# Per-parity batch counts for the attention semaphore waits, passed as arguments through the ScalarE and TensorE attention loops

A Trainium2 kernel in raw Bass, reviewed for correctness before it was run.

## The reference

~~~python
import numpy as np
import jax
import jax.numpy as jnp
def _softmax(x, axis=-1):
    return jax.nn.softmax(x, axis=axis)
def _gelu(x):
    return jax.nn.gelu(x, approximate=True)
def _silu(x):
    return jax.nn.silu(x)
def _sigmoid(x):
    return jax.nn.sigmoid(x)
def _layernorm(x, axis=-1, eps=1e-05):
    m = jnp.mean(x, axis=axis, keepdims=True)
    v = jnp.var(x, axis=axis, keepdims=True)
    return (x - m) / jnp.sqrt(v + eps)
def _scatter_add(tgt, idx, src, axis=0):
    return tgt.at[idx].add(src)
def _segment_sum(src, seg, n):
    return jax.ops.segment_sum(src, seg, n)
kernel_name = 'mk_seq_postln_d1_jaxref_r8_224473'
def setup_inputs(seed: int=0):
    np.random.seed(seed)
    _w = jnp.asarray
    def _L0_attn_setup():
        import jax, jax.numpy as jnp
        import numpy as np
        B, S, D = (2, 256, 128)
        H = 16
        HD = D // H
        FORESIGHT = -1000000000.0
        key = jax.random.key(seed)
        ks = jax.random.split(key, 8)
        s = 0.02
        return {'x': jax.random.normal(ks[0], (B, S, D), dtype=jnp.float32), 'Wq': jax.random.normal(ks[1], (D, H * HD), dtype=jnp.float32) * s, 'bq': jax.random.normal(ks[2], (H * HD,), dtype=jnp.float32) * s, 'Wk': jax.random.normal(ks[3], (D, H * HD), dtype=jnp.float32) * s, 'Wv': jax.random.normal(ks[4], (D, H * HD), dtype=jnp.float32) * s, 'Wo': jax.random.normal(ks[5], (H * HD, D), dtype=jnp.float32) * s, 'bo': jax.random.normal(ks[6], (D,), dtype=jnp.float32) * s}
    _L0_attn_in = _L0_attn_setup()
    def _L0_ffn_setup():
        import jax, jax.numpy as jnp
        import numpy as np
        H, I, E, NS, C = (128, 128, 6, 2, 2)
        TOPK = 2
        TEMP = 1.0
        EPS = 1e-06
        key = jax.random.key(seed)
        ks = jax.random.split(key, 20)
        sd = 0.02
        inp = {'x': jax.random.normal(ks[0], (4, 256, H), jnp.float32), 'router_W': jax.random.normal(ks[1], (C, H, E), jnp.float32) * sd, 'router_b': jax.random.normal(ks[2], (C, E), jnp.float32) * sd, 'gate_bias': jax.random.normal(ks[3], (C, E), jnp.float32) * sd, 'exp_Wup': jax.random.normal(ks[4], (E, H, I), jnp.float32) * sd, 'exp_bup': jnp.zeros((E, I), jnp.float32), 'exp_Wg': jax.random.normal(ks[5], (E, I, I), jnp.float32) * sd, 'exp_bg': jnp.zeros((E, I), jnp.float32), 'exp_Wdown': jax.random.normal(ks[6], (E, I, H), jnp.float32) * sd, 'exp_bdown': jnp.zeros((E, H), jnp.float32), 'share_Wup': jax.random.normal(ks[7], (H, NS * I), jnp.float32) * sd, 'share_bup': jnp.zeros((NS * I,), jnp.float32), 'share_Wg': jax.random.normal(ks[8], (I, I), jnp.float32) * sd, 'share_bg': jnp.zeros((I,), jnp.float32), 'share_Wdown': jax.random.normal(ks[9], (I, H), jnp.float32) * sd, 'share_bdown': jnp.zeros((H,), jnp.float32), 'norm_w': jnp.ones((C, H), jnp.float32)}
        return inp
    _L0_ffn_in = _L0_ffn_setup()
    _d = {'L0_attn_x': _L0_attn_in['x'], 'L0_attn_Wq': _L0_attn_in['Wq'], 'L0_attn_bq': _L0_attn_in['bq'], 'L0_attn_Wk': _L0_attn_in['Wk'], 'L0_attn_Wv': _L0_attn_in['Wv'], 'L0_attn_Wo': _L0_attn_in['Wo'], 'L0_attn_bo': _L0_attn_in['bo'], 'L0_ffn_router_W': _L0_ffn_in['router_W'], 'L0_ffn_router_b': _L0_ffn_in['router_b'], 'L0_ffn_gate_bias': _L0_ffn_in['gate_bias'], 'L0_ffn_exp_Wup': _L0_ffn_in['exp_Wup'], 'L0_ffn_exp_bup': _L0_ffn_in['exp_bup'], 'L0_ffn_exp_Wg': _L0_ffn_in['exp_Wg'], 'L0_ffn_exp_bg': _L0_ffn_in['exp_bg'], 'L0_ffn_exp_Wdown': _L0_ffn_in['exp_Wdown'], 'L0_ffn_exp_bdown': _L0_ffn_in['exp_bdown'], 'L0_ffn_share_Wup': _L0_ffn_in['share_Wup'], 'L0_ffn_share_bup': _L0_ffn_in['share_bup'], 'L0_ffn_share_Wg': _L0_ffn_in['share_Wg'], 'L0_ffn_share_bg': _L0_ffn_in['share_bg'], 'L0_ffn_share_Wdown': _L0_ffn_in['share_Wdown'], 'L0_ffn_share_bdown': _L0_ffn_in['share_bdown'], 'L0_ffn_norm_w': _L0_ffn_in['norm_w']}
    _x0 = _d['L0_attn_x']
    _d['L0_attn_x'] = jax.random.normal(jax.random.fold_in(jax.random.key(seed), 1), (8, 256, 128), dtype=_x0.dtype)
    del _x0
    return _d
def reference(L0_attn_x, L0_attn_Wq, L0_attn_bq, L0_attn_Wk, L0_attn_Wv, L0_attn_Wo, L0_attn_bo, L0_ffn_router_W, L0_ffn_router_b, L0_ffn_gate_bias, L0_ffn_exp_Wup, L0_ffn_exp_bup, L0_ffn_exp_Wg, L0_ffn_exp_bg, L0_ffn_exp_Wdown, L0_ffn_exp_bdown, L0_ffn_share_Wup, L0_ffn_share_bup, L0_ffn_share_Wg, L0_ffn_share_bg, L0_ffn_share_Wdown, L0_ffn_share_bdown, L0_ffn_norm_w):
    def _L0_attn_ref(x, Wq, bq, Wk, Wv, Wo, bo):
        import jax, jax.numpy as jnp
        import numpy as np
        B, S, D = (2, 256, 128)
        H = 16
        HD = D // H
        FORESIGHT = -1000000000.0
        b, s, _ = x.shape
        q = (x @ Wq + bq).reshape(b, s, H, HD).transpose(0, 2, 1, 3)
        k = (x @ Wk).reshape(b, s, H, HD).transpose(0, 2, 1, 3)
        v = (x @ Wv).reshape(b, s, H, HD).transpose(0, 2, 1, 3)
        scores = jnp.einsum('bhqd,bhkd->bhqk', q, k) / jnp.sqrt(jnp.float32(HD))
        slopes = 2.0 ** (-8.0 * jnp.arange(1, H + 1, dtype=jnp.float32) / H)
        positions = jnp.arange(s, dtype=jnp.float32)
        scores = scores - slopes[None, :, None, None] * positions[None, None, None, :]
        causal = jnp.tril(jnp.ones((s, s), dtype=bool))
        scores = jnp.where(causal[None, None, :, :], scores, FORESIGHT)
        attn = jax.nn.softmax(scores, axis=-1)
        out = jnp.einsum('bhqk,bhkd->bhqd', attn, v)
        out = out.transpose(0, 2, 1, 3).reshape(b, s, H * HD)
        return out @ Wo + bo
    def _L0_ffn_ref(x, router_W, router_b, gate_bias, exp_Wup, exp_bup, exp_Wg, exp_bg, exp_Wdown, exp_bdown, share_Wup, share_bup, share_Wg, share_bg, share_Wdown, share_bdown, norm_w):
        import jax, jax.numpy as jnp
        import numpy as np
        H, I, E, NS, C = (128, 128, 6, 2, 2)
        TOPK = 2
        TEMP = 1.0
        EPS = 1e-06
        B, S, Hd = x.shape
        xf = x.reshape(-1, Hd)
        for j in range(C):
            residual = xf
            gate = (xf @ router_W[j] + router_b[j]) / TEMP
            biased = gate + gate_bias[j]
            _, ids = jax.lax.top_k(biased, TOPK)
            sel = (ids[:, :, None] == jnp.arange(E)[None, None, :]).any(axis=1)
            weights = jax.nn.softmax(jnp.where(sel, gate, -jnp.inf), axis=-1)
            h = jnp.einsum('nh,ehi->eni', xf, exp_Wup) + exp_bup[:, None, :]
            h = jax.nn.silu(jnp.einsum('eni,eij->enj', h, exp_Wg) + exp_bg[:, None, :]) * h
            eo = jnp.einsum('eni,eih->enh', h, exp_Wdown) + exp_bdown[:, None, :]
            combined = jnp.einsum('ne,enh->nh', weights, eo)
            s = (xf @ share_Wup + share_bup).reshape(-1, NS, I)
            s = jax.nn.silu(s @ share_Wg + share_bg) * s
            share_out = (s @ share_Wdown + share_bdown).sum(axis=1)
            z = combined + share_out
            y = residual + z
            y = y * jax.lax.rsqrt(jnp.mean(y * y, axis=-1, keepdims=True) + EPS) * norm_w[j]
            xf = y
        return xf.reshape(B, S, Hd)
    x = L0_attn_x
    x = _layernorm(x + _L0_attn_ref(x, L0_attn_Wq, L0_attn_bq, L0_attn_Wk, L0_attn_Wv, L0_attn_Wo, L0_attn_bo), axis=-1)
    x = _layernorm(x + _L0_ffn_ref(x, L0_ffn_router_W, L0_ffn_router_b, L0_ffn_gate_bias, L0_ffn_exp_Wup, L0_ffn_exp_bup, L0_ffn_exp_Wg, L0_ffn_exp_bg, L0_ffn_exp_Wdown, L0_ffn_exp_bdown, L0_ffn_share_Wup, L0_ffn_share_bup, L0_ffn_share_Wg, L0_ffn_share_bg, L0_ffn_share_Wdown, L0_ffn_share_bdown, L0_ffn_norm_w), axis=-1)
    return x
_drawn_inputs = setup_inputs
def setup_inputs(seed=0):
    import zlib
    import numpy as np
    out = dict(_drawn_inputs(seed))
    spreads = {'L0_ffn_exp_bup': (0.0, 0.8),
     'L0_ffn_exp_bg': (0.0, 0.8),
     'L0_ffn_exp_bdown': (0.0, 0.298),
     'L0_ffn_share_bup': (0.0, 0.8),
     'L0_ffn_share_bg': (0.0, 0.8),
     'L0_ffn_share_bdown': (0.0, 0.313),
     'L0_ffn_norm_w': (1.0, 0.2)}
    factors = {'L0_attn_Wq': 8.0,
     'L0_attn_bq': 8.0,
     'L0_attn_Wk': 8.0,
     'L0_attn_Wv': 3.725,
     'L0_attn_Wo': 3.662,
     'L0_ffn_router_b': 5.162,
     'L0_ffn_gate_bias': 4.395,
     'L0_ffn_exp_Wup': 8.0,
     'L0_ffn_exp_Wg': 8.0,
     'L0_ffn_exp_Wdown': 8.0,
     'L0_ffn_share_Wup': 8.0,
     'L0_ffn_share_Wg': 8.0,
     'L0_ffn_share_Wdown': 8.0}
    for name, (base, spread) in spreads.items():
        noise = np.random.default_rng([zlib.crc32(name.encode()), seed]).standard_normal(out[name].shape)
        drawn = base * np.exp(spread * noise) if base else spread * noise
        out[name] = jnp.asarray(drawn.astype(out[name].dtype))
    for name, factor in factors.items():
        out[name] = (out[name] * factor).astype(out[name].dtype)
    return out
~~~

## The kernel before

This version passed the check below.

Parts that the change does not touch are left out, as marked.

~~~python
from contextlib import ExitStack
import concourse.bass as bass
from concourse import mybir
F32 = mybir.dt.float32
F32R = mybir.dt.float32r
BF16 = mybir.dt.bfloat16
ALU = mybir.AluOpType
ACT = mybir.ActivationFunctionType
AX = mybir.AxisListType
P = 128
B, S, D = 8, 256, 128
H, HD = 16, 8
TB = S // P
NT = B * TB
GT = 4
NG = NT // GT
GW = GT * P
U = 4
HU = H // U
NBANK = 3 * U
ROWS_QK = 3 * HD
ROWS_MAX = 96
ROWS_EXP = 128
QSCALE = float(HD) ** -0.5
LN_EPS = 1e-5
C, E, TOPK = 2, 6, 2
NS = 2
N = E + NS
FF_EPS = 1e-6
ROUTER_STEPS = 14
PREP_T, PREP_G, PREP_W = 1, 3, 6
def program(nc, x, Wq, bq, Wk, Wv, Wo, bo, router_W, router_b, gate_bias, exp_Wup, exp_bup, exp_Wg, exp_bg,
# ... lines 33 to 35 left out
    with ctx:
        def sb(name, shape, dt=F32):
            return ctx.enter_context(nc.sbuf_tensor(name, shape, dt))
        def sem(name):
            return ctx.enter_context(nc.semaphore(name))
        banks = ctx.enter_context(nc.psum_tensor("banks", [P, 8, 512], F32))
# ... lines 42 to 80 left out
        unit_rows_r = sb("unit_rows_r", [2 * E, E, P], F32R)
        before = sb("before", [P, E * E])
        rout_w = sb("rout_w", [P, C, E])
        rout_hi = sb("rout_hi", [P, C, E], F32R)
# ... lines 85 to 89 left out
        def sba(name, shape, dt=F32):
            return attention.enter_context(nc.sbuf_tensor(name, shape, dt))
# ... lines 92 to 141 left out
        q_rows = nc.dram_tensor("q_rows", [3, HD * H, B * S], F32, kind="Internal").ap()
        const_rows = nc.dram_tensor("const_rows", [4 + 2 * H, H, S], F32, kind="Internal").ap()
        k_rows = nc.dram_tensor("k_rows", [3, HD * H, B * S], F32, kind="Internal").ap()
# ... lines 145 to 164 left out
        rows_out = [sem(f"rows_out{g}") for g in range(NG)]
        st_in = [[sem(f"st_in{p}{u}") for u in range(U)] for p in range(2)]
        s_done = sem("s_done")
        max_done = sem("max_done")
# ... lines 169 to 171 left out
        mT_copied = sem("mT_copied")
        m_in = [[sem(f"m_in{p}{u}") for u in range(U)] for p in range(2)]
        st_done = sem("st_done")
        exp_done = sem("exp_done")
# ... lines 176 to 217 left out
        up_done = sem("up_done")
        wb_done = sem("wb_done")
        silu_done = sem("silu_done")
        hid_done = sem("hid_done")
        hidw_done = sem("hidw_done")
        hsum_done = sem("hsum_done")
        down_done = sem("down_done")
        ysum_done = sem("ysum_done")
        ssq_done = sem("ssq_done")
        ms_done = sem("ms_done")
        rms_done = sem("rms_done")
        y_done = sem("y_done")
        xend_done = sem("xend_done")
        bn2_done = sem("bn2_done")
        mv2_done = sem("mv2_done")
        var2_done = sem("var2_done")
        rstd2_done = sem("rstd2_done")
        o_ready = sem("o_ready")
        def wait(eng, s, value):
            if not isinstance(value, int) or value > 0:
                eng.wait_ge(s, value)
        from_1 = {"pe": (oT_done, onT_done, proj_done, av_done, down_done),
                  "dve": (res1_done, norm_done, x1_done, hid_done, ms_done, bn2_done, var2_done, hidw_done, ysum_done, flo_done),
                  "act": (silu_done, wT_copied),
                  "pool": (rstd1_done, hsum_done, xend_done)}
        def wait_from_1(eng, s, value):
            if not isinstance(value, int) or value > 0:
                eng.wait_ge(s, value + 1)
        def start_from_1(eng, name):
            for s in from_1[name]:
                eng.sem_inc(s, 1)
        def batches_of(b, p):
            return (b - p) // 2 + 1 if isinstance(b, int) else (b + (2 - p)) // 2
        max_bank = [banks[:, 0, :], banks[:, 1, :]]
        exp_bank0 = banks[:, 2:4, :].rearrange("p a c -> p (a c)")
        exp_bank1 = banks[:, 4, :]
        av_bank = [banks[:, 5, 0:S], banks[:, 6, 0:S]]
        misc = banks[:, 7, :]
        gate_bank, up_bank, wb_bank, fT_bank = (banks[:, n, :] for n in range(4))
        rout_bank, wT_bank = banks[:, 4, 0:GT * E], banks[0:2 * E, 5, :]
        down_bank = [banks[:, 6, :], banks[:, 7, :]]
        def steps_of(pair):
            return [(4 * pair + n, n % 2, n // 2) for n in range(4)]
        block = ctx.enter_context(nc.Block())
        @block.sync
        def _(sp):
            x_tiles = x.rearrange("b (u p) d -> p (b u) d", p=P)
            for g in range(NG):
                sp.dma_start(x_sb[:, GT * g:GT * g + GT, :], x_tiles[:, GT * g:GT * g + GT, :]).then_inc(x_loaded[g], 16)
            sp.dma_start(bo_all[:], bo.rearrange("(o d) -> o d", o=1).broadcast_to((P, D))).then_inc(c_loaded, 16)
            sp.dma_start(wo[:], Wo).then_inc(c_loaded, 16)
            sp.dma_start(up_w[:, 0:E, :], exp_Wup.rearrange("e h i -> h e i")).then_inc(fw_in, 16)
            sp.dma_start(up_w[:, E:N, :], share_Wup.rearrange("h (s i) -> h s i", s=NS)).then_inc(fw_in, 16)
            sp.dma_start(gate_w[:, 0:E, :], exp_Wg.rearrange("e h i -> h e i")).then_inc(fw_in, 16)
            sp.dma_start(gate_w[:, E, :], share_Wg).then_inc(fw_in, 16)
            sp.dma_start(down_w[:, 0:E, :], exp_Wdown.rearrange("e h i -> h e i")).then_inc(fw_in, 16)
            sp.dma_start(down_w[:, E, :], share_Wdown).then_inc(fw_in, 16)
            for n in range(2):
                sp.dma_start(down_b[E * n:E * n + E, :], exp_bdown).then_inc(fw_in, 16)
            sp.dma_start(down_b[2 * E:2 * E + 1, :], share_bdown.rearrange("(o d) -> o d", o=1)).then_inc(fw_in, 16)
            sp.dma_start(b_rows[0:E, :], exp_bup).then_inc(fw_in, 16)
            sp.dma_start(b_rows[E:2 * E, :], exp_bg).then_inc(fw_in, 16)
            sp.dma_start(b_rows[2 * E:2 * E + NS, :], share_bup.rearrange("(s d) -> s d", s=NS)).then_inc(fw_in, 16)
            sp.dma_start(b_rows[2 * E + NS:2 * E + NS + 1, :], share_bg.rearrange("(o d) -> o d", o=1)).then_inc(fw_in, 16)
            sp.dma_start(unit_rows[:], unit_c).then_inc(fw_in, 16)
            sp.dma_start(before[:], before_c).then_inc(fw_in, 16)
            sp.dma_start(rout_w[:], router_W.rearrange("c h e -> h c e")).then_inc(fw_in, 16)
            for dst, src in ((rout_b, router_b), (rout_gb, gate_bias), (norm_all, norm_w)):
# ... lines 286 to 292 left out
            def stacks_in(b, p, u):
                for dst, src in ((q_st, q_rows), (k_st, k_rows)):
                    sp.dma_start(dst[p][0:24, HU * u:HU * (u + 1), :].bitcast(F32),
                                 src[:, :, bass.ds(b * S, S)].rearrange("n (d h) t -> (n d) h t", h=H)[:, HU * u:HU * (u + 1), :]
                                 ).then_inc(st_in[p][u], 16)
            rows_to_dram(0)
            sp.wait_ge(rows_out[0], 96)
# ... lines 300 to 320 left out
        def _(pool):
# ... lines 322 to 342 left out
            def causal_select(n, r, half):
                pool.wait_ge(exp_done, 2 * n + half + 1)
                wait(pool, step_done, 2 * n + half)
                pool.tensor_tensor(step[:, 1:2], step[:, 0:1], step[:, 0:1], ALU.mult).then_inc(step_done, 1)
                v = probs[r][:, half * HU * S:half * HU * S + HU * (P if half else S)].rearrange("p (h q) -> p h q", h=HU)[:, :, 0:P]
                pool.affine_select(out=v, in_=v, compare_op=ALU.is_ge, fill=0.0, base=0,
                                   pattern=[[0, HU], [1, P]], channel_multiplier=-1).then_inc(sel_done, 1)
            def rstd(b):
                pool.wait_ge(var1_done, b + 1)
                pool.tensor_tensor(rstd1[:], var1[:], minus_half[:, 0:TB], ALU.pow).then_inc(rstd1_done, 1)
            def batch(b, p, first, last):
                for u in range(U):
                    for half in range(2):
                        causal_select(4 * b + u, u % 2, half)
                    if u == 1 and not last:
                        stage_v(b + 1, 1 - p)
                if not first:
                    rstd(b - 1)
            pool.wait_ge(v_copied, 1)
            stage_v(0, 0)
            pool.wait_ge(v_copied, NG)
            batch(0, 0, True, False)
            with pool.Fori(0, B // 2 - 1) as pair:
                batch(2 * pair + 1, 1, False, False)
                batch(2 * pair + 2, 0, False, False)
            batch(B - 1, 1, False, True)
            rstd(B - 1)
            def stage_x(group, q):
# ... lines 371 to 398 left out
        def _(act):
# ... lines 400 to 409 left out
            for g in range(NG):
                act.wait_ge(xT_done, g + 1)
                wait(act, qkv_done, 3 * (g - 1))
                act.copy(xT_hi[:, g % 2, :], banks[:, g % 2, :]).then_inc(xhi_done, 1)
                if g >= 2:
# ... lines 415 to 419 left out
                act.wait_ge(qkv_done, 3 * g + 3)
                act.copy(v_sb[:, GT * g:GT * g + GT, :].rearrange("p t d -> p (t d)"), banks[:, 4, :]).then_inc(v_copied, 1)
                if g == 0:
                    act.wait_ge(const_copied, 16)
                    act.wait_ge(st_zero, 4)
                    for p in range(2):
                        act.dma_start(k_st[p][24:26, :, :].bitcast(F32), const_rows[0:2]).then_inc(const_in, 16)
                        act.dma_start(q_st[p][24:26, :, :].bitcast(F32), const_rows[2:4]).then_inc(const_in, 16)
                        act.dma_start(k_st[p][ROWS_MAX:ROWS_EXP, :, :].bitcast(F32), const_rows[4:4 + 2 * H]).then_inc(const_in, 16)
            for half in range(2):
                act.wait_ge(upT_done, half + 1)
                act.copy(up_t[:, 4 * half:4 * half + 4, :].rearrange("p n i -> p (n i)"), banks[:, 5 + half, :]).then_inc(upT_copied, 1)
            act.wait_ge(bcol_done, 1)
            act.copy(b_cols[:], banks[:, 7, 0:2 * E + NS + 1]).then_inc(bcol_copied, 1)
            act.wait_ge(fw_in, 16 * 19)
            act.copy(up_hi[:], up_w[:]).then_inc(fw_hi, 1)
            for half in range(2):
                act.wait_ge(wg_made, half + 1)
                act.copy(gate_hi[:, 4 * half:4 * half + 4, :].rearrange("p n i -> p (n i)"), banks[:, 5 + half, :]).then_inc(fw_hi, 1)
            def exps(n, r):
                for half, bank, lo, w in ((0, exp_bank0, 0, HU * S), (1, exp_bank1, HU * S, HU * P)):
                    act.wait_ge(st_done, 2 * n + half + 1)
                    if not half:
                        wait_from_1(act, av_done, n - 1)
                    act.activation(probs[r][:, lo:lo + w], bank, ACT.Exp).then_inc(exp_done, 1)
            def copy_av(b, p, u):
                n = 4 * b + u
                wait_from_1(act, av_done, n + 1)
                if u == 0:
                    wait_from_1(act, oT_done, 2 * (b - 1))
                act.copy(o_t[p][:, u, :], av_bank[u % 2]).then_inc(ot_copied, 1)
            def m_rows_in(b, p):
                act.wait_ge(mT_done, b + 1)
                for u in range(U):
                    wait(act, m_in[1 - p][u], 16 * batches_of(b - 1, 1 - p))
                act.copy(m_rows[:], misc[0:2 * H, 0:S]).then_inc(mT_copied, 1)
                act.wait_ge(mT_copied, b + 1)
                wait(act, st_done, 8 * (b - 1))
                for u in range(U):
                    act.dma_start(q_st[p][ROWS_MAX:ROWS_EXP, HU * u:HU * (u + 1), :].bitcast(F32),
                                  m_rows[:].bitcast(F32).rearrange("r (o t) -> r o t", o=1).broadcast_to((2 * H, HU, S))).then_inc(m_in[p][u], 16)
            def batch(b, p, first, last):
                if not first:
                    copy_av(b - 1, 1 - p, 3)
                exps(4 * b, 0)
                exps(4 * b + 1, 1)
                copy_av(b, p, 0)
                exps(4 * b + 2, 0)
                if not first:
                    copy_onT(b - 1)
                copy_av(b, p, 1)
                exps(4 * b + 3, 1)
                copy_av(b, p, 2)
                if not last:
                    m_rows_in(b + 1, 1 - p)
            def copy_onT(b):
                wait_from_1(act, onT_done, b + 1)
                wait_from_1(act, proj_done, b)
                act.copy(o_norm_t[:], misc[:, 0:S]).then_inc(onT_copied, 1)
            m_rows_in(0, 0)
            batch(0, 0, True, False)
            with act.Fori(0, B // 2 - 1) as pair:
                batch(2 * pair + 1, 1, False, False)
                batch(2 * pair + 2, 0, False, False)
            batch(B - 1, 1, False, True)
            copy_av(B - 1, 1, 3)
            copy_onT(B - 1)
            def high_part(s, q):
                act.wait_ge(fT_done, s + 1)
                act.copy(f_hi[q][:], fT_bank).then_inc(fhi_done, 1)
            def router_tanh(s):
                act.wait_ge(rt, ROUTER_STEPS * s + ROUTER_STEPS - 3)
                act.activation(g_tanh[:], g_diff[:], ACT.Tanh).then_inc(tanh_done, 1)
            def weights_t(s, q):
                act.wait_ge(wT_done, s + 1)
                act.copy(w_t[q][0:2 * E, :], wT_bank).then_inc(wT_copied, 1)
            def squares_of(s, q):
                wait_from_1(act, ysum_done, s + 1)
                wait_from_1(act, ms_done, s)
                for t in range(GT):
                    last = act.activation(squares[:, t, :], y_sum[q][:, t, :], ACT.Square, accum_out=ssq[:, t:t + 1])
                last.then_inc(ssq_done, 1)
            act.wait_ge(xin_ready, 1)
            high_part(0, 0)
            router_tanh(0)
            act.wait_ge(wt_ready, 2)
            weights_t(0, 0)
            with act.Fori(0, NG // 2) as pair:
                for s, q, rnd in steps_of(pair):
                    for e in range(N):
                        act.wait_ge(gate_done, N * s + e + 1)
                        wait_from_1(act, hid_done, N * s + max(e - 1, 0))
                        act.activation(silu[e % 2][:], gate_bank, ACT.Silu, bias=gate_b[:, e:e + 1]).then_inc(silu_done, 1)
                        if e == PREP_T:
                            high_part(s + 1, 1 - q)
                        if e == PREP_G:
# ... lines 516 to 520 left out
        def _(dve):
# ... lines 522 to 531 left out
            def cols(w, n):
                return w if n == 2 else w.rearrange("p (h d) -> p d h", h=H)
            def as_cols(w, n):
                return w if n == 2 else w.rearrange("p (d h) -> p d h", h=H)
            for n in range(3):
                src = wqs[:] if n == 0 else w_in[:, n, :]
                dve.tensor_copy(as_cols(w_hi[:, n, :], n), cols(src, n)).then_inc(w_split, 1)
                dve.wait_ge(w_split, 2 * n + 1)
# ... lines 540 to 565 left out
            def maxima(b, k):
                u, part = divmod(k, 3)
                dve.wait_ge(s_done, NBANK * b + k + 1)
                if k == 0:
                    wait(dve, m_lo, b)
                if part == 0:
                    dst, heads = m_neg[:, 0, HU * u:HU * u + HU], HU
                else:
                    h0 = HU * u + 2 * (part - 1)
                    dst, heads = m_neg[:, 1, h0:h0 + 2], 2
                dve.tensor_reduce(dst, max_bank[k % 2].rearrange("p (h k) -> p h k", h=heads), AX.X, ALU.max, negate=True).then_inc(max_done, 1)
            def split_m(b):
                dve.wait_ge(max_done, NBANK * (b + 1))
                wait(dve, mT_done, b)
                dve.tensor_copy(m_split[:, :, 0:H], m_neg[:]).then_inc(m_hi, 1)
                dve.wait_ge(m_hi, b + 1)
# ... lines 582 to 609 left out
            def layernorm(b):
# ... lines 611 to 613 left out
                last.then_inc(x1_done, 1)
            def batch(b, first, last):
                for k in range(NBANK):
                    if not last:
                        maxima(b + 1, k)
                    if k in (3, 6) and not first:
                        normalise(b - 1, k // 4)
                if not first:
                    residual(b - 1)
                if not last:
                    split_m(b + 1)
                if not first:
                    moments(b - 1)
                    layernorm(b - 1)
# ... lines 628 to 630 left out
            split_m(0)
            batch(0, True, False)
            with dve.Fori(1, B - 1) as b:
                batch(b, False, False)
            batch(B - 1, False, True)
            normalise(B - 1, 0)
            normalise(B - 1, 1)
# ... lines 638 to 643 left out
            def over_tiles(row):
                return row.rearrange("p (o e) -> p o e", o=1).broadcast_to((P, GT, E))
            def route(s, rnd):
                n = [0]
# ... lines 648 to 662 left out
                flat = ties[:].rearrange("p t e f -> p t (e f)")
                done(dve.tensor_tensor(flat, flat, before[:].rearrange("p (o n) -> p o n", o=1).broadcast_to((P, GT, E * E)), ALU.mult))
                ready()
                done(dve.tensor_tensor(beats[:], beats[:], ties[:], ALU.add))
# ... lines 667 to 684 left out
            def unit(s, e):
                up_b = b_cols[:, e:e + 1] if e < E else b_cols[:, E + e:E + e + 1]
                wait_from_1(dve, silu_done, N * s + e + 1)
                dve.wait_ge(up_done, N * s + e + 1)
                if e >= E:
                    wait_from_1(dve, hsum_done, s)
                    dve.scalar_tensor_tensor(out=hid_s[e - E][:], in0=up_bank, scalar=up_b, in1=silu[e % 2][:], op0=ALU.add, op1=ALU.mult).then_inc(hid_done, 1)
                    return
                dve.scalar_tensor_tensor(out=hid[e % 2][:], in0=up_bank, scalar=up_b, in1=silu[e % 2][:], op0=ALU.add, op1=ALU.mult).then_inc(hid_done, 1)
                wait_from_1(dve, hid_done, N * s + e + 1)
# ... lines 695 to 697 left out
            def add_residual(s, q, rnd):
                wait_from_1(dve, down_done, (E + 1) * (s + 1))
                src = x_in[q] if rnd == 0 else y_out[q]
                dve.tensor_tensor(y_sum[q][:].rearrange("p t d -> p (t d)"), down_bank[q], src[:].rearrange("p t d -> p (t d)"), ALU.add).then_inc(ysum_done, 1)
            def mean_square(s):
                dve.wait_ge(ssq_done, s + 1)
                dve.tensor_scalar(ms[:], ssq[:], 1.0 / D, FF_EPS, ALU.mult, ALU.add).then_inc(ms_done, 1)
            def rms_norm(s, q, rnd):
                dve.wait_ge(rms_done, s + 1)
                dst = y_out[q] if rnd == 0 else y_end[q]
                for t in range(GT):
                    last = dve.scalar_tensor_tensor(out=dst[:, t, :], in0=y_sum[q][:, t, :], scalar=rms_inv[:, t:t + 1], in1=norm_all[:, rnd, :], op0=ALU.mult, op1=ALU.mult)
# ... lines 710 to 730 left out
            with dve.Fori(0, NG // 2) as pair:
                for s, q, rnd in steps_of(pair):
                    next_rnd = rnd if q == 0 else 1 - rnd
                    for e in range(N):
                        unit(s, e)
# ... lines 736 to 748 left out
        def _(pe):
            start_from_1(pe, "pe")
            pe.wait_ge(c_loaded, 16 * 5)
            pe.wait_ge(ones_ready, 3)
            pe.wait_ge(bq_cols, 1)
            pe.matmul(banks[:, 7, 0:1], bq_perm[:], scale_one[:]).then_inc(bq_made, 1)
            pe.wait_ge(bq_ready, 1)
            pe.wait_ge(w_split, 6)
            PASSES = ((w_hi, xT_hi), (w_hi, xT_lo), (w_lo, xT_hi))
            def transpose_x(g):
                pe.wait_ge(x_loaded[g], 16)
                wait(pe, xlo_done, g - 1)
                for t in range(GT):
                    last = pe.transpose(banks[:, g % 2, P * t:P * t + P], x_sb[:, GT * g + t, :], ident[:])
                last.then_inc(xT_done, 1)
            transpose_x(0)
            for g in range(NG):
                if g + 1 < NG:
                    transpose_x(g + 1)
                pe.wait_ge(xhi_done, g + 1)
                pe.wait_ge(xlo_done, g + 1)
                for n in range(2):
                    wait(pe, qkl_done, 2 * (g - 1) + n + 1)
                    for k, (w, xt) in enumerate(PASSES):
                        last = pe.matmul(banks[:, 2 + n, :], w[:, n, :], xt[:, g % 2, :], start=(k == 0), stop=(k == 2))
                    last.then_inc(qkv_done, 1)
                wait(pe, v_copied, g)
                for t in range(GT):
                    for k, (w, xt) in enumerate(PASSES):
                        last = pe.matmul(banks[:, 4, P * t:P * t + P], xt[:, g % 2, P * t:P * t + P], w[:, 2, :], start=(k == 0), stop=(k == 2))
                last.then_inc(qkv_done, 1)
            def scores_for_max(b, p, k):
                u, part = divmod(k, 3)
                if part == 0:
                    pe.wait_ge(st_in[p][u], 32 * batches_of(b, p))
                wait(pe, max_done, NBANK * b + k - 1)
                bank = max_bank[k % 2]
                if part == 0:
                    heads, width, keys, q0 = HU, P, P, 0
                else:
                    heads, width, keys, q0 = 2, S, S, P
                pe.matmul(bank.rearrange("p (h k) -> p h k", h=heads)[:, :, width - P:width], ident_bf[:], causal_bf[:, 0:heads, :],
                          start=True, stop=False, skip_group_check=True)
                for j in range(heads):
                    h = HU * u + 2 * max(part - 1, 0) + j
                    last = pe.matmul(bank[:, width * j:width * (j + 1)], q_st[p][0:ROWS_MAX, h, q0:q0 + P], k_st[p][0:ROWS_MAX, h, 0:keys],
                                     start=False, stop=True, skip_group_check=True)
                last.then_inc(s_done, 1)
            def scores_for_exp(b, p, u):
                n = 4 * b + u
                pe.wait_ge(m_in[p][u], 16 * batches_of(b, p))
                wait(pe, exp_done, 2 * n - 1)
                for j in range(HU):
                    h = HU * u + j
                    last = pe.matmul(exp_bank0[:, S * j:S * j + S], k_st[p][0:ROWS_EXP, h, 0:P], q_st[p][0:ROWS_EXP, h, :])
                last.then_inc(st_done, 1)
                wait(pe, exp_done, 2 * n)
                for j in range(HU):
                    h = HU * u + j
                    last = pe.matmul(exp_bank1[:, P * j:P * j + P], k_st[p][0:ROWS_EXP, h, P:S], q_st[p][0:ROWS_EXP, h, P:S])
                last.then_inc(st_done, 1)
            def product_with_v(b, p, u):
                n = 4 * b + u
                r = u % 2
                if u == 0:
                    pe.wait_ge(v_ready, b + 1)
                wait(pe, ot_copied, n - 1)
                pe.wait_ge(sel_done, 2 * n + 1)
                for j in range(HU):
                    pe.matmul(av_bank[r][32 * j:32 * j + 32, :], v_st[p][:, 0, HU * u + j, :], probs[r][:, S * j:S * j + S],
                              start=True, stop=False, skip_group_check=True, tile_position=(0, 32 * j))
                pe.wait_ge(sel_done, 2 * n + 2)
                for j in range(HU):
                    last = pe.matmul(av_bank[r][32 * j:32 * j + 32, P:S], v_st[p][:, 1, HU * u + j, :], probs[r][:, HU * S + P * j:HU * S + P * j + P],
                                     start=False, stop=True, skip_group_check=True, tile_position=(0, 32 * j))
                last.then_inc(av_done, 1)
            def transpose_m(b):
                pe.wait_ge(m_lo, b + 1)
                wait_from_1(pe, res1_done, b - 1)
                for t in range(TB):
                    last = pe.transpose(misc[0:2 * H, P * t:P * t + P], m_split[:, t, :].bitcast(F32), ident[:])
                last.then_inc(mT_done, 1)
            def transpose_o(b, p, t):
                if t == 0:
                    pe.wait_ge(ot_copied, 4 * (b + 1))
                    pe.wait_ge(mT_copied, min(b + 2, B) if isinstance(b, int) else b + 2)
                    wait_from_1(pe, res1_done, b)
                else:
                    wait_from_1(pe, norm_done, 2 * b + 1)
                for u in range(U):
                    last = pe.transpose(misc[:, P * u:P * u + P], o_t[p][:, u, P * t:P * t + P], ident[:])
                last.then_inc(oT_done, 1)
            def transpose_norm(b):
                wait_from_1(pe, norm_done, 2 * b + 2)
                for t in range(TB):
                    last = pe.transpose(misc[:, P * t:P * t + P], o_norm[:, t, :], ident[:])
                last.then_inc(onT_done, 1)
            def project(b):
                pe.wait_ge(onT_copied, b + 1)
                for t in range(TB):
                    last = pe.matmul(misc[:, P * t:P * t + P], o_norm_t[:, P * t:P * t + P], wo[:])
                last.then_inc(proj_done, 1)
            def batch(b, p, first, last):
                def maxima(*ks):
                    if not last:
                        for k in ks:
                            scores_for_max(b + 1, 1 - p, k)
                maxima(0, 1)
                scores_for_exp(b, p, 0)
                maxima(2)
                if not first:
                    transpose_o(b - 1, 1 - p, 0)
                maxima(3, 4)
                scores_for_exp(b, p, 1)
                maxima(5)
                if not first:
                    transpose_o(b - 1, 1 - p, 1)
                product_with_v(b, p, 0)
                maxima(6, 7)
                scores_for_exp(b, p, 2)
                if not first:
                    transpose_norm(b - 1)
                maxima(8, 9)
                product_with_v(b, p, 1)
                maxima(10)
                if not first:
                    project(b - 1)
                maxima(11)
                scores_for_exp(b, p, 3)
                product_with_v(b, p, 2)
                if not last:
                    transpose_m(b + 1)
                product_with_v(b, p, 3)
            pe.wait_ge(fw_in, 16 * 19)
            for half in range(2):
                for n in range(4):
                    last = pe.transpose(banks[:, 5 + half, P * n:P * n + P], up_w[:, 4 * half + n, :], ident[:])
                last.then_inc(upT_done, 1)
            pe.transpose(banks[:, 7, 0:2 * E + NS + 1], b_rows[:], ident[0:2 * E + NS + 1, 0:2 * E + NS + 1]).then_inc(bcol_done, 1)
            for half in range(2):
                pe.wait_ge(upT_copied, half + 1)
                for n in range(4):
                    e = 4 * half + n
                    last = pe.matmul(banks[:, 5 + half, P * n:P * n + P], up_t[:, e, :], gate_w[:, min(e, E), :])
                last.then_inc(wg_made, 1)
            pe.wait_ge(bcol_copied, 1)
            for e in range(N):
                col = e if e < E else E + e
                last = pe.matmul(banks[:, 7, e:e + 1], gate_w[:, min(e, E), :], b_cols[:, col:col + 1])
            last.then_inc(bg_made, 1)
            pe.wait_ge(fw_lo, 3)
            pe.wait_ge(gb_ready, 2)
            pe.wait_ge(rw_split, 3)
            pe.wait_ge(const_in, 16 * 6)
            pe.wait_ge(xlo_done, NG)
            pe.wait_ge(qkl_done, 2 * NG)
            pe.wait_ge(v_copied, NG)
            for k in range(NBANK):
                scores_for_max(0, 0, k)
            transpose_m(0)
            batch(0, 0, True, False)
            with pe.Fori(0, B // 2 - 1) as pair:
                batch(2 * pair + 1, 1, False, False)
                batch(2 * pair + 2, 0, False, False)
            batch(B - 1, 1, False, True)
            transpose_o(B - 1, 1, 0)
            transpose_o(B - 1, 1, 1)
            transpose_norm(B - 1)
            project(B - 1)
            def three_passes(bank, w_h, w_l, q, done):
                for k, (w, f) in enumerate(((w_h, f_hi), (w_h, f_lo), (w_l, f_hi))):
                    last = pe.matmul(bank, w, f[q][:], start=(k == 0), stop=(k == 2))
                last.then_inc(done, 1)
            def transposes(s, q, src, produced, count):
                pe.wait_ge(produced, count)
                wait_from_1(pe, flo_done, s)
                for t in range(GT):
                    last = pe.transpose(fT_bank[:, P * t:P * t + P], src[:, t, :], ident[:])
                last.then_inc(fT_done, 1)
            def gates(s, q, rnd):
                pe.wait_ge(fhi_done, s + 1)
                wait_from_1(pe, flo_done, s + 1)
                for t in range(GT):
                    for k, (f, w) in enumerate(((f_hi, rout_hi), (f_hi, rout_lo), (f_lo, rout_hi))):
                        last = pe.matmul(rout_bank[:, E * t:E * t + E], f[q][:, P * t:P * t + P], w[:, rnd, :], start=(k == 0), stop=(k == 2))
                last.then_inc(gates_done, 1)
            def weights_t(s):
                pe.wait_ge(rt, ROUTER_STEPS * (s + 1))
                wait_from_1(pe, wT_copied, s)
                for t in range(GT):
                    last = pe.transpose(wT_bank[:, P * t:P * t + P], w_tok_s[:, t, :].bitcast(F32), ident[:])
                last.then_inc(wT_done, 1)
            def down(s, q, tile, w, first, last_one):
                for t in range(GT):
                    last = pe.matmul(down_bank[q][:, P * t:P * t + P], tile[:, P * t:P * t + P], w, start=(first and t == 0), stop=last_one, skip_group_check=True)
                return last
            wait_from_1(pe, res1_done, B)
            pe.wait_ge(exp_done, 8 * B)
# ... lines 947 to 950 left out
            with pe.Fori(0, NG // 2) as pair:
                for s, q, rnd in steps_of(pair):
                    next_rnd = rnd if q == 0 else 1 - rnd
                    def down_unit(e):
                        if e < E:
                            wait_from_1(pe, hidw_done, E * s + e + 1)
                            down(s, q, hid_w[e % 2], down_w[:, e, :], False, False).then_inc(down_done, 1)
                        elif e == N - 1:
                            wait_from_1(pe, hsum_done, s + 1)
                            down(s, q, hid_sum, down_w[:, E, :], False, True).then_inc(down_done, 1)
                    for e in range(N):
                        wait_from_1(pe, silu_done, N * s + e)
# ... lines 963 to 970 left out
                        if e == 0:
                            wait_from_1(pe, ysum_done, s - 1 if q or rnd else s)
                            down(s, q, w_t[q].bitcast(F32), down_b[:], True, False)
                        else:
                            down_unit(e - 1)
                        if e == PREP_T:
                            if rnd == 0 and q == 0:
                                transposes(s + 1, 1, x_in[1], xin_ready, 2 * pair + 2)
                            elif rnd == C - 1 and q == 1:
                                transposes(s + 1, 0, x_in[0], xin_ready, 2 * pair + 3)
                            else:
                                transposes(s + 1, 1 - q, y_out[1 - q], y_done, s)
                        if e == PREP_G:
# ... lines 984 to 987 left out
_INS = ['L0_attn_x', 'L0_attn_Wq', 'L0_attn_bq', 'L0_attn_Wk', 'L0_attn_Wv', 'L0_attn_Wo', 'L0_attn_bo',
# ... lines 989 to 991 left out
def constants():
# ... lines 993 to 1003 left out
    for e in range(E):
        unit[:, e, e, :] = 1
    before = np.zeros((P, E, E), np.float32)
    before[:] = np.arange(E)[None, :] < np.arange(E)[:, None]
    return {"ident_c": ident, "causal_c": causal, "alibi_c": rows, "unit_c": unit.reshape(2 * E, E * P),
            "before_c": before.reshape(P, E * E)}
def kernel(**inputs):
    import numpy as _np
    import concourse.bacc as _bacc
    from concourse import mybir as _mybir
    from concourse.bass_utils import run_bass_kernel_spmd as _run
    nc = _bacc.Bacc("TRN2", target_bir_lowering=False, num_devices=1)
    arrays, args = {}, []
    for name, a in [(n, inputs[n]) for n in _INS] + list(constants().items()):
        a = _np.ascontiguousarray(a)
        arrays[f"in_{name}_dram"] = a
        args.append(nc.dram_tensor(f"in_{name}_dram", a.shape, _mybir.dt.from_np(a.dtype), kind="ExternalInput").ap())
    args.append(nc.dram_tensor("out_0_dram", (B, S, D), F32, kind="ExternalOutput").ap())
    program(nc, *args)
    r = _run(nc, [arrays], core_ids=[0])
    return r.results[0]["out_0_dram"]
~~~

## The change

The attention pipeline double-buffers its query and key stacks by batch parity. Each parity and unit has its own completion semaphores, `st_in[p][u]` and `m_in[p][u]`, so each wait needs the number of batches of that parity so far. The change drops `batches_of`, which derived that number from the batch index by a floor division, sometimes on a loop expression. The callers now pass it in directly as `nth`, or `before` for the preceding batch, as `pair + 1`, `pair + 2` or a constant. This leaves simple sums of the loop variable in the wait values and removes the separate integer and expression branches.

~~~diff
--- before.py
+++ after.py
@@ -245,10 +245,8 @@
                 eng.wait_ge(s, value + 1)
         def start_from_1(eng, name):
             for s in from_1[name]:
                 eng.sem_inc(s, 1)
-        def batches_of(b, p):
-            return (b - p) // 2 + 1 if isinstance(b, int) else (b + (2 - p)) // 2
         max_bank = [banks[:, 0, :], banks[:, 1, :]]
         exp_bank0 = banks[:, 2:4, :].rearrange("p a c -> p (a c)")
         exp_bank1 = banks[:, 4, :]
         av_bank = [banks[:, 5, 0:S], banks[:, 6, 0:S]]
@@ -447,19 +445,19 @@
                 wait_from_1(act, av_done, n + 1)
                 if u == 0:
                     wait_from_1(act, oT_done, 2 * (b - 1))
                 act.copy(o_t[p][:, u, :], av_bank[u % 2]).then_inc(ot_copied, 1)
-            def m_rows_in(b, p):
+            def m_rows_in(b, p, before):
                 act.wait_ge(mT_done, b + 1)
                 for u in range(U):
-                    wait(act, m_in[1 - p][u], 16 * batches_of(b - 1, 1 - p))
+                    wait(act, m_in[1 - p][u], 16 * before)
                 act.copy(m_rows[:], misc[0:2 * H, 0:S]).then_inc(mT_copied, 1)
                 act.wait_ge(mT_copied, b + 1)
                 wait(act, st_done, 8 * (b - 1))
                 for u in range(U):
                     act.dma_start(q_st[p][ROWS_MAX:ROWS_EXP, HU * u:HU * (u + 1), :].bitcast(F32),
                                   m_rows[:].bitcast(F32).rearrange("r (o t) -> r o t", o=1).broadcast_to((2 * H, HU, S))).then_inc(m_in[p][u], 16)
-            def batch(b, p, first, last):
+            def batch(b, p, nth, first, last):
                 if not first:
                     copy_av(b - 1, 1 - p, 3)
                 exps(4 * b, 0)
                 exps(4 * b + 1, 1)
@@ -470,19 +468,19 @@
                 copy_av(b, p, 1)
                 exps(4 * b + 3, 1)
                 copy_av(b, p, 2)
                 if not last:
-                    m_rows_in(b + 1, 1 - p)
+                    m_rows_in(b + 1, 1 - p, nth)
             def copy_onT(b):
                 wait_from_1(act, onT_done, b + 1)
                 wait_from_1(act, proj_done, b)
                 act.copy(o_norm_t[:], misc[:, 0:S]).then_inc(onT_copied, 1)
-            m_rows_in(0, 0)
-            batch(0, 0, True, False)
+            m_rows_in(0, 0, 0)
+            batch(0, 0, 1, True, False)
             with act.Fori(0, B // 2 - 1) as pair:
-                batch(2 * pair + 1, 1, False, False)
-                batch(2 * pair + 2, 0, False, False)
-            batch(B - 1, 1, False, True)
+                batch(2 * pair + 1, 1, pair + 1, False, False)
+                batch(2 * pair + 2, 0, pair + 2, False, False)
+            batch(B - 1, 1, B // 2, False, True)
             copy_av(B - 1, 1, 3)
             copy_onT(B - 1)
             def high_part(s, q):
                 act.wait_ge(fT_done, s + 1)
@@ -776,12 +774,12 @@
                 for t in range(GT):
                     for k, (w, xt) in enumerate(PASSES):
                         last = pe.matmul(banks[:, 4, P * t:P * t + P], xt[:, g % 2, P * t:P * t + P], w[:, 2, :], start=(k == 0), stop=(k == 2))
                 last.then_inc(qkv_done, 1)
-            def scores_for_max(b, p, k):
+            def scores_for_max(b, p, nth, k):
                 u, part = divmod(k, 3)
                 if part == 0:
-                    pe.wait_ge(st_in[p][u], 32 * batches_of(b, p))
+                    pe.wait_ge(st_in[p][u], 32 * nth)
                 wait(pe, max_done, NBANK * b + k - 1)
                 bank = max_bank[k % 2]
                 if part == 0:
                     heads, width, keys, q0 = HU, P, P, 0
@@ -793,11 +791,11 @@
                     h = HU * u + 2 * max(part - 1, 0) + j
                     last = pe.matmul(bank[:, width * j:width * (j + 1)], q_st[p][0:ROWS_MAX, h, q0:q0 + P], k_st[p][0:ROWS_MAX, h, 0:keys],
                                      start=False, stop=True, skip_group_check=True)
                 last.then_inc(s_done, 1)
-            def scores_for_exp(b, p, u):
+            def scores_for_exp(b, p, nth, u):
                 n = 4 * b + u
-                pe.wait_ge(m_in[p][u], 16 * batches_of(b, p))
+                pe.wait_ge(m_in[p][u], 16 * nth)
                 wait(pe, exp_done, 2 * n - 1)
                 for j in range(HU):
                     h = HU * u + j
                     last = pe.matmul(exp_bank0[:, S * j:S * j + S], k_st[p][0:ROWS_EXP, h, 0:P], q_st[p][0:ROWS_EXP, h, :])
@@ -847,35 +845,35 @@
                 pe.wait_ge(onT_copied, b + 1)
                 for t in range(TB):
                     last = pe.matmul(misc[:, P * t:P * t + P], o_norm_t[:, P * t:P * t + P], wo[:])
                 last.then_inc(proj_done, 1)
-            def batch(b, p, first, last):
+            def batch(b, p, nth, first, last):
                 def maxima(*ks):
                     if not last:
                         for k in ks:
-                            scores_for_max(b + 1, 1 - p, k)
+                            scores_for_max(b + 1, 1 - p, nth + p, k)
                 maxima(0, 1)
-                scores_for_exp(b, p, 0)
+                scores_for_exp(b, p, nth, 0)
                 maxima(2)
                 if not first:
                     transpose_o(b - 1, 1 - p, 0)
                 maxima(3, 4)
-                scores_for_exp(b, p, 1)
+                scores_for_exp(b, p, nth, 1)
                 maxima(5)
                 if not first:
                     transpose_o(b - 1, 1 - p, 1)
                 product_with_v(b, p, 0)
                 maxima(6, 7)
-                scores_for_exp(b, p, 2)
+                scores_for_exp(b, p, nth, 2)
                 if not first:
                     transpose_norm(b - 1)
                 maxima(8, 9)
                 product_with_v(b, p, 1)
                 maxima(10)
                 if not first:
                     project(b - 1)
                 maxima(11)
-                scores_for_exp(b, p, 3)
+                scores_for_exp(b, p, nth, 3)
                 product_with_v(b, p, 2)
                 if not last:
                     transpose_m(b + 1)
                 product_with_v(b, p, 3)
@@ -903,15 +901,15 @@
             pe.wait_ge(xlo_done, NG)
             pe.wait_ge(qkl_done, 2 * NG)
             pe.wait_ge(v_copied, NG)
             for k in range(NBANK):
-                scores_for_max(0, 0, k)
+                scores_for_max(0, 0, 1, k)
             transpose_m(0)
-            batch(0, 0, True, False)
+            batch(0, 0, 1, True, False)
             with pe.Fori(0, B // 2 - 1) as pair:
-                batch(2 * pair + 1, 1, False, False)
-                batch(2 * pair + 2, 0, False, False)
-            batch(B - 1, 1, False, True)
+                batch(2 * pair + 1, 1, pair + 1, False, False)
+                batch(2 * pair + 2, 0, pair + 2, False, False)
+            batch(B - 1, 1, B // 2, False, True)
             transpose_o(B - 1, 1, 0)
             transpose_o(B - 1, 1, 1)
             transpose_norm(B - 1)
             project(B - 1)
~~~

## The check

The check is the build for the chip, then a run in the instruction-level simulator with its race detector on. The run must end, and the outputs must be finite and agree with the reference within bounds. The ways it can end:

A. it passes
B. a data race: two accesses to the same memory (SBUF, PSUM or DRAM) that nothing orders, a PSUM bank conflict among them
C. a semaphore race: a wait that different increments can meet, or an increment or clear that is not ordered with a wait and can change what the wait sees
D. deadlock or hang: instructions wait on each other for ever, whether the build finds the cycle, the simulator stops, or the run times out
E. NaN or inf turns up in an output or on the way
F. wrong values: finite, but they differ from the reference by more than the check allows
G. a read of memory that was never written or still holds another tile's data, or an access out of bounds
H. the build refuses the kernel: no space, an operand or instruction that the hardware rules do not allow, or a check of the builder such as low-precision accumulation
I. the chip stops the program with an error

## The review, before the run

The edit moves no instruction, buffer, bank, DMA or increment. Only the values of three waits are computed differently, so the question is whether each value is unchanged on every trip, and whether the new expressions build.

**Reference values.** For batch b of parity p = b % 2, the old helper gives b//2 + 1. That is 1, 1, 2, 2, 3, 3, 4, 4 for b = 0 to 7. `Fori(0, B // 2 - 1)` with B = 8 gives pair = 0, 1, 2, which covers batches 1 to 6.

**`nth` at the callers (ACT and PE alike).**
- `batch(0, 0, 1, ...)` passes 1, which is right.
- `batch(2 * pair + 1, 1, pair + 1, ...)` passes 1, 2, 3 for b = 1, 3, 5, which is right.
- `batch(2 * pair + 2, 0, pair + 2, ...)` passes 2, 3, 4 for b = 2, 4, 6, which is right.
- `batch(B - 1, 1, B // 2, ...)` passes 4 for b = 7, which is right.

**`st_in` on PE.** `stacks_in` raises `st_in[p][u]` by 32 per batch: two DMAs of 16 each. The wait is `32 * nth`, but for the next batch, through `scores_for_max(b + 1, 1 - p, nth + p, k)`.
- From an even b, batch b+1 has the same ordinal, and p = 0 adds nothing.
- From an odd b, the ordinal grows by one, and p = 1 adds it.
- Walking b = 0 to 6, the targets for batches 1 to 7 are 1, 2, 2, 3, 3, 4, 4, as before.
- The prologue `scores_for_max(0, 0, 1, k)` waits for 32, and the last batch skips maxima.

This is the easiest place to be one off, and it deserves the least trust. Too small a count would let PE read a stack still being refilled. Too large a count would stall for ever. Neither occurs.

**`m_in` on PE.** `pe.wait_ge(m_in[p][u], 16 * nth)` needs one 16-count broadcast DMA per batch of that parity. For b = 7 it waits for 64, which the DMAs for batches 1, 3, 5 and 7 supply. All four `scores_for_exp` calls carry the new argument.

**`m_in` on ACT.** `m_rows_in(b + 1, 1 - p, nth)` waits on `m_in[1 - (1 - p)]`, that is `m_in[p]`, at 16 times the ordinal of batch b. This protects `m_rows` from being overwritten while the previous broadcast still reads it.
- Batch 0 waits `m_in[0]` for 16.
- The odd loop batch waits `m_in[1]` for 16(pair + 1).
- The even loop batch waits `m_in[0]` for 16(pair + 2).

Each equals exactly what has been issued on that semaphore, so the wait neither passes early nor deadlocks. `m_rows_in(0, 0, 0)` gives 0, and `wait` skips it. The old helper also gave (−2)//2 + 1 = 0.

**DMA completion.** The Trainium skill's "DMA: Bandwidth & Descriptors" says only the full increment means that data has landed. Every target here is the full cumulative count on that slot's own semaphore.

**Other orders.** The waits on `mT_done`, `mT_copied`, `st_done`, `exp_done`, `av_done` and `max_done` are untouched. Bank sharing and the `start=` flags on PE are untouched too.

**Build.** Adding a constant to a loop variable and multiplying by an integer on the left were already used, for example `dve.wait_ge(m_hi, b + 1)` and `NBANK * (b + 1)`. `nth + p` with p = 0 is harmless, like `4 * b + u` with u = 0. The parameter `before` shadows the SBUF tensor `before` only inside `m_rows_in`, which never uses the tensor. VectorE's `route` still sees the outer name. The signatures and shown calls match.

**Residual risk.** A leftover use of `batches_of` in an omitted part, such as the rest of the sync block or `stage_v`, would raise a NameError at build. The visible uses are exactly the three replaced. The shown single counters such as `st_done` would serve a reuse guard without a parity count.

**Numerics, shapes, initialisation.** Nothing here changes against the version that passed.

Chances: A 94%, B 1%, C 0.5%, D 1%, E 0.3%, F 0.7%, G 0.5%, H 1.8%, I 0.2%.

Forecast: A.

## The result

The version passed the check.

## Why

The version passed, and the visible code explains it: each replaced value equals the old one on every trip, and no instruction, increment, buffer or bank moved.

**Values per caller.** With B = 8, `Fori(0, B // 2 - 1)` runs pair = 0, 1, 2.
- On a loop expression the old helper gave `(b + (2 - p)) // 2`.
- For b = 2·pair + 1, p = 1 this is (2·pair + 2)/2 = pair + 1. For b = 2·pair + 2, p = 0 it is (2·pair + 4)/2 = pair + 2.
- The callers now pass exactly `pair + 1` and `pair + 2`. The outer batches pass 1 and `B // 2` = 4, which the integer branch also gave.

**Next batch on PE.** `scores_for_max(b + 1, 1 - p, nth + p, k)` needs the ordinal of the following batch.
- An even batch is followed by the odd batch of the same ordinal. An odd batch is followed by an even one whose ordinal is one higher. `nth + p` says both.
- The targets for batches 1 to 7 are 1, 2, 2, 3, 3, 4, 4, times 32.
- A plausible slip is `nth + 1 - p`. Batch 2 would then wait `st_in[0][u]` only to 32, which batch 0 already reached, so this wait would no longer order PE's reads after the refill of `q_st[0]` and `k_st[0]`. Batch 1 would wait for 64, which needs the stacks of batch 3. Not run.

**`m_rows` on ACT.** The broadcast DMAs of batch b read `m_rows`, and `act.copy(m_rows[:], misc[0:2 * H, 0:S])` for batch b + 1 overwrites it.
- `wait(act, m_in[1 - p][u], 16 * before)` orders them directly. There `before` is the ordinal of batch b, so the target equals everything issued so far on that semaphore.
- One less would make this wait pass early, but the shown lines still order the copy: it also follows `act.wait_ge(mT_done, b + 1)`, and PE issues that `transpose_m` after all four `scores_for_exp` calls of the preceding batch have waited for its full `m_in` counts. Here the `m_in` wait on ACT repeats an order that `mT_done` already carries.
- One more would block ACT: in its code order the wait stands before the `act.dma_start` that would supply the missing 16. Neither was run.
- The first call passes 0, and `wait` drops it, as the old value (−2)//2 + 1 = 0 was dropped.

**`m_in` on PE.** `pe.wait_ge(m_in[p][u], 16 * nth)` waits for one DMA per batch of that parity.
- A later batch's increments cannot fill this count early. Before ACT issues the DMAs of batch b + 2 it passes `wait(act, st_done, 8 * (b - 1))`, which for that batch means 8(b + 1). All eight increments of batch b must have come, and PE raises them after its waits.

**Build.** The new values use only a sum with a constant and a product with one, forms already present in `NBANK * b + k - 1` and `4 * b + u`. The parameter `before` hides the SBUF tensor `before` only inside `m_rows_in`, which does not use that tensor.

**What is not settled.** The calls of `stacks_in` and their reuse guard are in omitted lines. That `st_in[p][u]` rises by 32 per batch rests on the two DMAs shown in its body and on one call per unit and batch. The pass shows that no executed omitted line still calls the deleted helper. It does not show that each wait is necessary.

## On a chip

A simulator pass does not show how DMA increments arrive on hardware. The Trainium skill's "DMA: Bandwidth & Descriptors" says up to 16 engines finish independently and that counts of two DMAs in flight on one semaphore can mix; the code meets this for `m_in` with full cumulative counts and the `st_done` guard, while for `st_in` the guard against a later refill is not shown. No chip run is shown.

## The review in hindsight

The forecast was right. The deciding step was the table of ordinals for b = 0 to 7, set against each caller's argument, and then the separate check of `nth + p`, the one place where the ordinal of a different batch is derived.

One statement goes further than the code allows. "Too large a count would stall for ever" is certain for the ACT wait on `m_in`, because ACT itself issues the missing DMAs later in its own order. For `st_in`, at a batch whose parity has a later refill, it depends on whether the sync engine may refill a stack before PE has used it, and those lines are omitted.

The review also checked that the `m_in` targets match the increments but did not close the opposite danger, that a later same-parity DMA supplies part of the count. `wait(act, st_done, 8 * (b - 1))` closes it. The change did not touch that line, so the conclusion is unaffected.

## What to carry to other kernels

When a semaphore target is rewritten from a computed value to a passed argument, tabulate old and new for the prologue, every loop trip and the epilogue, and check most closely the call that derives the count for the next or previous batch. With per-parity semaphores the next batch's ordinal rises only when the parity wraps, so the correction depends on p. For a DMA semaphore, check both that the target is the full cumulative count and that no later DMA on the same semaphore can fill it early.
